# A change to a kernel

A Trainium2 kernel in raw Bass. Each change is traced through the code before it is run; then its result is given, and at the end why.

## The inputs

The reference program's inputs, by name, type and shape:

~~~text
L0_attn_x: float32 [4, 1024, 256]
L0_attn_Wq: float32 [2048, 256]
L0_attn_Wk: float32 [512, 256]
L0_attn_Wv: float32 [512, 256]
L0_attn_Wo: float32 [256, 2048]
L0_ffn_gate_w: float32 [256, 64]
L0_ffn_bias: float32 [64]
L0_ffn_w_gate: float32 [64, 256, 96]
L0_ffn_w_up: float32 [64, 256, 96]
L0_ffn_w_down: float32 [64, 96, 256]
L0_ffn_ws_gate: float32 [256, 96]
L0_ffn_ws_up: float32 [256, 96]
L0_ffn_ws_down: float32 [96, 256]
~~~

## The kernel

This version passes the check below. Parts that the changes do not touch are left out, as marked.

~~~python
from contextlib import ExitStack
import numpy as np
import concourse.bass as bass
from concourse import mybir
F32 = mybir.dt.float32
F32R = mybir.dt.float32r
BF16 = mybir.dt.bfloat16
I32 = mybir.dt.int32
ALU = mybir.AluOpType
ACT = mybir.ActivationFunctionType
AX = mybir.AxisListType
P = 128
B, SEQ, HID = 4, 1024, 256
HEADS, KV_HEADS, HD = 16, 4, 128
GROUP = HEADS // KV_HEADS
NT = SEQ // P
NC = HID // P
EPS = 1e-5
NEG = -1e30
WA = NC * 4 * HD
WB = NC * 2 * HD
WO = GROUP * HID
WPACK = WA + WB + WO
MACROS_PER_GROUP = NT // 2
GROUPS = B * KV_HEADS
# ... lines 26 to 32 stand in the diff
    return NT - 1 - m
def row_tile(r):
    m = (r // 8) % MACROS_PER_GROUP
    return big_tile(m) if r % 8 < GROUP else m
def row_chunks(r):
    blocks = row_tile(r) + 1
    return [(first, min(4, blocks - first)) for first in range(0, blocks, 4)]
CHUNKS_BEFORE = [0]
for _r in range(ROWS):
    CHUNKS_BEFORE.append(CHUNKS_BEFORE[-1] + len(row_chunks(_r)))
def part_blocks(p):
    return row_tile(4 * p) + 1
# ... lines 45 to 50 left out
    if s >= 0 and e == 2 and m8 + 1 < MACROS:
        return [("q", m8 + 1, 0)]
    return []
def after_transposes(s):
    if s < 0:
        return []
    macro, e = divmod(s, 8)
    g, m = divmod(macro, MACROS_PER_GROUP)
    b = g // KV_HEADS
    there = macro < MACROS
    out = []
    if e == 4 and macro + 1 < MACROS:
# ... lines 63 to 70 stand in the diff
        out.append(("k" if m < 2 else "v", g + 1, m % 2))
    return out
def units_at(s):
    return before_transposes(s) + after_transposes(s)
FIRST_UNITS = [("xt", 0, u) for u in range(4)] + [("k", 0, 0), ("k", 0, 1), ("q", 0, 0), ("q", 0, 1), ("v", 0, 0), ("v", 0, 1)]
def misc_uses():
    order = list(FIRST_UNITS)
    for s in range(ROW_STEPS):
        order += [u for u in units_at(s) if u[0] != "av"]
    return order
MISC_ORDER = misc_uses()
# ... lines 82 to 88 stand in the diff
        def sb(name, shape, dt=F32):
            return ctx.enter_context(nc.sbuf_tensor(name, shape, dt))
        def sem(name):
            return ctx.enter_context(nc.semaphore(name))
        ident = sb("ident", [P, P])
        ident_bf = sb("ident_bf", [P, P], BF16)
        mask_bf = sb("mask_bf", [P, P], BF16)
        cosT = sb("cosT", [P, NT, P])
        sinT = sb("sinT", [P, NT, P])
        xT = sb("xT", [P, 2, 2, NC, NT, P], F32R)
        raw_kv = sb("raw_kv", [P, NC, 2 * HD])
        raw_q = sb("raw_q", [P, 2, NC, 2 * HD])
        raw_o = sb("raw_o", [P, GROUP, HID])
        w_kv = sb("w_kv", [P, 2, NC, 2 * HD], F32R)
        w_q = sb("w_q", [P, 2, 2, NC, 2 * HD], F32R)
        w_o = sb("w_o", [P, 2, GROUP, HID], F32R)
        q = sb("q", [P, 2, 2, GROUP, 2, P], F32R)
        kT = sb("kT", [P, 2, 2, SEQ], F32R)
        v = sb("v", [P, 2, 2, NT, HD], F32R)
        probs = sb("probs", [P, 3, SEQ])
        pT = sb("pT", [P, 2, PSLOTS, GROUP, P], F32R)
        avT = sb("avT", [P, 2, GROUP, P], F32R)
        y = sb("y", [P, NT, HID])
        xw = sb("xw", [P, NT, HID])
        xb = sb("xb", [P, NT, HID])
# ... lines 114 to 116 left out
        row_sum = sb("row_sum", [P, 16])
        inv_sum = sb("inv_sum", [P, 16])
        stats, mv = sb("stats", [P, NT, 6]), sb("mv", [P, NT, 2])
        var, rstd, newton = sb("var", [P, NT]), sb("rstd", [P, NT]), sb("newton", [P, NT])
        s_ps = ctx.enter_context(nc.psum_tensor("s_ps", [P, 2, SEQ], F32))
        t_ps = [ctx.enter_context(nc.psum_tensor(f"t_ps{i}", [P, 512], F32)) for i in range(2)]
        av_ps = ctx.enter_context(nc.psum_tensor("av_ps", [P, 512], F32))
        misc_ps = ctx.enter_context(nc.psum_tensor("misc_ps", [P, 512], F32))
        ident_in, tables_in, masks_in = sem("ident_in"), sem("tables_in"), sem("masks_in")
        table_ready, table_read = sem("table_ready"), sem("table_read")
        zeroed, zeros_out = sem("zeroed"), sem("zeros_out")
        kv_in, q_in, o_in = sem("kv_in"), sem("q_in"), sem("o_in")
        kv_hi, kv_lo, wq_hi, wq_lo, o_hi, o_lo = (sem(n) for n in ("kv_hi", "kv_lo", "wq_hi", "wq_lo", "o_hi", "o_lo"))
        xt_ready, xt_hi, xt_lo = sem("xt_ready"), sem("xt_hi"), sem("xt_lo")
        qk_ready, cos_done, swap_done, sin_done, rope_done = (sem(n) for n in ("qk_ready", "cos_done", "swap_done", "sin_done", "rope_done"))
# ... lines 132 to 138 stand in the diff
        chain, settle, rstd_ready, applied = sem("norm_chain"), sem("stats_settled"), sem("rstd_ready"), sem("applied")
        xw_in, xb_in, x1_done, x1_out, x2_out = (sem(n) for n in ("xw_in", "xb_in", "x1_done", "x1_out", "x2_out"))
        block = ctx.enter_context(nc.Block())
        def tiles(a):
            return a.rearrange("(t p) n -> p t n", p=P)
        def pair(a, m):
            return a[:, m:NT - m:NT - 1 - 2 * m]
        def norms_before(kind, b):
            order = [("x", 0)]
            for n in range(B):
                order += ([("x", n + 1)] if n + 1 < B else []) + [("y", n), ("x1", n)]
            return order.index((kind, b))
        def norm_at(s):
            b, at = divmod(s, BATCH_STEPS)
            for first, kind, of in ((Y_NORM, "y", b - 1), (X1_NORM, "x1", b - 1), (X_NORM, "x", b + 1)):
                if 0 <= of < B and first <= at < first + STAT_STAGES + 8:
                    return kind, of, at - first
            return None
        @block.sync
        def _(sp):
            sp.dma_start(ident[:], consts["ident"]).then_inc(ident_in, 16)
            sp.dma_start(xw[:], tiles(x[0])).then_inc(xw_in, 16)
            sp.dma_start(probs[:, 0], consts["cos"].rearrange("p t d -> p (t d)")).then_inc(tables_in, 16)
            sp.dma_start(probs[:, 1], consts["sin"].rearrange("p t d -> p (t d)")).then_inc(tables_in, 16)
            def weights(group):
                g = group % KV_HEADS
# ... lines 165 to 176 left out
            def finished(b):
# ... lines 178 to 180 left out
                sp.dma_start(tiles(rows[b * SEQ:(b + 1) * SEQ, 0:HID]), xw[:]).then_inc(x2_out, 16)
# ... lines 182 to 185 left out
            for group in range(1, GROUPS):
                weights(group)
                b = group // KV_HEADS
                if group % KV_HEADS == 2:
                    if b >= 1:
# ... lines 191 to 193 left out
                        sp.wait_ge(x2_out, 16 * b)
                    else:
                        sp.wait_ge(xt_ready, 4)
                    if b + 1 < B:
                        sp.dma_start(xw[:], tiles(x[b + 1])).then_inc(xw_in, 16)
            finished(B - 1)
            sp.wait_ge(x1_out, 16 * B)
            sp.wait_ge(x2_out, 16 * B)
        @block.tensor
        def _(pe):
            def begin_misc(unit):
                if not MISC_AT[unit]:
                    pe.wait_ge(table_read, 4)
                    return
                kind, of, n = MISC_ORDER[MISC_AT[unit] - 1]
                if kind == "xt":
                    pe.wait_ge(xt_lo, 4 * of + n + 1)
                elif kind in "qk":
                    pe.wait_ge(swap_done, ROPE_AT[kind, of, n] + 1)
# ... lines 213 to 219 stand in the diff
                begin_misc(("xt", b, u))
                for i in range(4):
                    last = pe.transpose(misc_ps[:, i * P:(i + 1) * P], xw[:, 4 * half + i, c * P:(c + 1) * P], ident[:])
                last.then_inc(xt_ready, 1)
            PASSES = [(c, a, s) for c in range(NC) for a, s in ((0, 0), (0, 1), (1, 0))]
            def project_q(macro, half):
                g, m = divmod(macro, MACROS_PER_GROUP)
                b = g // KV_HEADS
                begin_misc(("q", macro, half))
                pe.wait_ge(xt_lo, 4 * (b + 1))
                pe.wait_ge(wq_lo, g + 1)
                for h in range(2):
                    for n, (c, a, s) in enumerate(PASSES):
                        last = pe.matmul(misc_ps[:, h * 256:(h + 1) * 256], w_q[:, s, half, c, h * HD:(h + 1) * HD],
                                         pair(xT[:, b % 2, a, c], m), start=(n == 0), stop=(n == len(PASSES) - 1))
                last.then_inc(qk_ready, 1)
            def project_k(g, u):
                b = g // KV_HEADS
                begin_misc(("k", g, u))
                pe.wait_ge(xt_lo, 4 * (b + 1))
                pe.wait_ge(kv_lo, g + 1)
                for n, (c, a, s) in enumerate(PASSES):
                    last = pe.matmul(misc_ps[:], w_kv[:, s, c, 0:HD], xT[:, b % 2, a, c, 4 * u:4 * u + 4],
                                     start=(n == 0), stop=(n == len(PASSES) - 1))
                last.then_inc(qk_ready, 1)
            def project_v(g, u):
                b = g // KV_HEADS
                begin_misc(("v", g, u))
                pe.wait_ge(xt_lo, 4 * (b + 1))
                pe.wait_ge(kv_lo, g + 1)
                for t in range(4):
                    for n, (c, a, s) in enumerate(PASSES):
                        last = pe.matmul(misc_ps[:, t * HD:(t + 1) * HD], xT[:, b % 2, a, c, 4 * u + t], w_kv[:, s, c, HD:2 * HD],
                                         start=(n == 0), stop=(n == len(PASSES) - 1))
                last.then_inc(v_ready, 1)
            def scores(r):
                macro, e = divmod(r, 8)
                g, h, big = macro // MACROS_PER_GROUP, e % 4, e < 4
                if r >= 2:
                    pe.wait_ge(exp_done, r - 1)
                if big and h % 2 == 0:
                    pe.wait_ge(qk_lo, ROPE_AT["q", macro, h // 2] + 1)
                if macro % MACROS_PER_GROUP == 0 and e == 0:
                    pe.wait_ge(qk_lo, ROPE_AT["k", g, 1] + 1)
                width = (row_tile(r) + 1) * P
                for lo in range(0, width, 512):
                    hi = min(width, lo + 512)
                    out = s_ps[:, r % 2, lo:hi]
                    for n, (a, s) in enumerate(((0, 0), (0, 1), (1, 0))):
                        if n == 2 and hi == width:
                            pe.matmul(s_ps[:, r % 2, width - P:width], ident_bf[:], mask_bf[:], start=False, stop=False)
# ... lines 271 to 277 stand in the diff
                        pe.wait_ge(t_lo, n - 1)
                    for j in range(count):
                        last = pe.transpose(t_ps[n % 2][:, j * P:(j + 1) * P], probs[:, r % 3, (first + j) * P:(first + j + 1) * P], ident[:])
                    last.then_inc(t_ready, 1)
            def attend(p, half):
                g = p // 8
                blocks = part_blocks(p)
                middle = (blocks + 1) // 2
                begin, end = ((0, middle), (middle, blocks), (0, blocks))[half]
                if begin == 0:
                    pe.wait_ge(t_lo, CHUNKS_BEFORE[4 * p + 4])
                    pe.wait_ge(v_lo, V_AT["v", g, 1] + 1)
                    if p:
                        pe.wait_ge(av_lo, p)
                for j in range(begin, end):
                    for n, (a, s) in enumerate(((0, 0), (0, 1), (1, 0))):
                        last = pe.matmul(av_ps[:], v[:, g % 2, a, j], pT[:, s, part_slot(p) + j],
# ... lines 295 to 309 stand in the diff
                    transpose_x(of, n)
                elif kind == "q":
                    project_q(of, n)
                elif kind == "k":
                    project_k(of, n)
                elif kind == "v":
                    project_v(of, n)
# ... lines 317 to 323 stand in the diff
                if n >= 1:
                    pe.wait_ge(table_read, n)
                for i in range(4):
                    t = 4 * (n % 2) + i
                    last = pe.transpose(misc_ps[:, i * P:(i + 1) * P], probs[:, n // 2, t * P:(t + 1) * P], ident[:])
                last.then_inc(table_ready, 1)
            for u in FIRST_UNITS:
                unit(*u)
            pe.wait_ge(masks_in, 32)
            for s in range(-1, ROW_STEPS):
                if s + 1 < ROWS:
# ... lines 335 to 337 left out
                if 1 <= s <= ROWS:
                    transpose_probs(s - 1)
                for u in after_transposes(s):
                    unit(*u)
        @block.vector
        def _(dve):
            link = Links(dve, chain, 0, 0)
            def norm_stage(kind, b, i):
                src = xb if kind == "x1" else xw
                if i == 0:
# ... lines 348 to 354 stand in the diff
                    for t in (2 * i, 2 * i + 1):
                        last = dve.bn_stats(stats[:, t], src[:, t])
                    if i == 3:
                        link(last)
                        dve.sem_inc(settle, 1)
                elif i == 4:
                    if norms_before(kind, b):
                        dve.wait_ge(applied, 8 * norms_before(kind, b))
                    for t in range(NT):
                        last = dve.bn_aggr(mv[:, t], stats[:, t])
                    link(last)
                elif i == 5:
                    link(dve.tensor_scalar(var[:], mv[:, :, 1], EPS, None, ALU.add))
                    link(dve.tensor_scalar(rstd[:].bitcast(I32), var[:].bitcast(I32), 1, None, ALU.arith_shift_right))
                    link(dve.tensor_scalar(rstd[:].bitcast(I32), rstd[:].bitcast(I32), -1.0, float(0x5F3759DF), ALU.mult, ALU.add))
                elif i < 9:
# ... lines 371 to 374 left out
            def x_low(b, u):
# ... lines 376 to 378 left out
                dve.tensor_tensor(lo, misc_ps[:].rearrange("p (t n) -> p t n", n=P), hi.bitcast(F32), ALU.subtract).then_inc(xt_lo, 1)
            def rope_cos(kind, of, half):
# ... lines 381 to 386 left out
                    shape = lambda a: a.rearrange("p (h t n) -> p h t n", h=2, t=2)
                else:
                    table = cosT[:, 4 * half:4 * half + 4]
                    shape = lambda a: a.rearrange("p (t n) -> p t n", n=P)
                dve.tensor_tensor(shape(rope_c[:, n % 2]), shape(misc_ps[:]), table, ALU.mult).then_inc(cos_done, 1)
            def v_low(g, u):
                n = V_AT["v", g, u]
                dve.wait_ge(v_hi, n + 1)
                hi, lo = (v[:, g % 2, s, 4 * u:4 * u + 4] for s in range(2))
                dve.tensor_tensor(lo, misc_ps[:].rearrange("p (t n) -> p t n", n=HD), hi.bitcast(F32), ALU.subtract).then_inc(v_lo, 1)
# ... lines 397 to 405 stand in the diff
                    n = CHUNKS_BEFORE[r] + u
                    dve.wait_ge(t_hi, n + 1)
                    hi, lo = (pT[:, s, slot + first:slot + first + count, r % 4] for s in range(2))
                    dve.tensor_tensor(lo, t_ps[n % 2][:, 0:count * P].rearrange("p (j n) -> p j n", n=P),
                                      hi.bitcast(F32), ALU.subtract).then_inc(t_lo, 1)
# ... lines 411 to 432 stand in the diff
                elif kind in "qk":
                    rope_cos(kind, of, n)
                elif kind == "v":
# ... lines 436 to 444 stand in the diff
            for i in range(STAT_STAGES):
                norm_stage("x", 0, i)
# ... lines 447 to 454 stand in the diff
                    probs_low(s - 1)
                for u in units_at(s):
                    unit(*u)
                norm = norm_at(s)
                if norm and norm[2] < STAT_STAGES:
                    norm_stage(*norm)
            for s in range(ROW_STEPS, B * BATCH_STEPS + X_NORM):
                norm = norm_at(s)
                if norm and norm[2] < STAT_STAGES:
                    norm_stage(*norm)
        @block.scalar
        def _(act):
            def x_high(b, u):
                c, half = u % NC, u // NC
                act.wait_ge(xt_ready, 4 * b + u + 1)
# ... lines 470 to 472 left out
                act.activation(xT[:, b % 2, 0, c, 4 * half:4 * half + 4], misc_ps[:].rearrange("p (t n) -> p t n", n=P), ACT.Copy).then_inc(xt_hi, 1)
            def rope_swap(kind, of, half):
                n = ROPE_AT[kind, of, half]
                act.wait_ge(cos_done, n + 1)
                act.activation(rope_s[0:64, n % 2], misc_ps[64:128], ACT.Copy)
                act.activation(rope_s[64:128, n % 2], misc_ps[0:64], ACT.Copy).then_inc(swap_done, 1)
# ... lines 479 to 490 left out
            def v_high(g, u):
# ... lines 492 to 494 left out
                act.activation(v[:, g % 2, 0, 4 * u:4 * u + 4], misc_ps[:].rearrange("p (t n) -> p t n", n=HD), ACT.Copy).then_inc(v_hi, 1)
            def exponentials(r):
                width = (row_tile(r) + 1) * P
# ... lines 498 to 502 left out
                act.activation(probs[:, r % 3, 0:width], s_ps[:, r % 2, 0:width], ACT.Exp, bias=neg_max[:, r % 16:r % 16 + 1],
                               accum_out=row_sum[:, r % 16:r % 16 + 1]).then_inc(exp_done, 1)
            def probs_high(r):
                p = r // 4
                slot = part_slot(p)
                if r % 4 == 0 and p - p % 2 > 0:
                    act.wait_ge(av_ready, p - p % 2)
                for u, (first, count) in enumerate(row_chunks(r)):
                    n = CHUNKS_BEFORE[r] + u
                    act.wait_ge(t_ready, n + 1)
                    act.activation(pT[:, 0, slot + first:slot + first + count, r % 4],
                                   t_ps[n % 2][:, 0:count * P].rearrange("p (j n) -> p j n", n=P), ACT.Copy).then_inc(t_hi, 1)
# ... lines 515 to 521 stand in the diff
                if g:
                    act.wait_ge(v_ready, 2 * g)
                act.activation(w_kv[:, 0], raw_kv[:], ACT.Copy).then_inc(kv_hi, 1)
            def split_q(g):
                act.wait_ge(q_in, 32 * (g + 1))
                if g:
                    act.wait_ge(qk_ready, ROPE_AT["q", 4 * g - 1, 1] + 1)
                act.activation(w_q[:, 0], raw_q[:], ACT.Copy).then_inc(wq_hi, 1)
# ... lines 530 to 536 stand in the diff
                    x_high(of, n)
                elif kind in "qk":
                    rope_swap(kind, of, n)
                elif kind == "v":
                    v_high(of, n)
                elif kind == "av" and n:
                    attended_high(of)
            split_kv(0)
            split_q(0)
            for n in range(2):
                act.wait_ge(table_ready, 2 + n + 1)
                act.activation(sinT[0:64, 4 * n:4 * n + 4], misc_ps[64:128].rearrange("p (t n) -> p t n", n=P), ACT.Copy)
                act.activation(sinT[64:128, 4 * n:4 * n + 4], misc_ps[0:64].rearrange("p (t n) -> p t n", n=P), ACT.Copy).then_inc(table_read, 1)
# ... lines 550 to 554 left out
            for s in range(-1, ROW_STEPS):
                if 1 <= s <= ROWS:
                    probs_high(s - 1)
                if s + 1 < ROWS:
# ... lines 559 to 561 left out
                for u in units_at(s - 2):
                    if u[0] in "qk":
                        rope_high(*u)
                macro, e = divmod(s, 8)
                g, m = divmod(macro, MACROS_PER_GROUP)
                if s >= 0 and g + 1 < GROUPS:
                    if (m, e) == (0, 1):
                        split_kv(g + 1)
                    if (m, e) == (2, 6):
                        split_q(g + 1)
                if 1 <= g < GROUPS and (m, e) == (0, 5):
# ... lines 573 to 582 stand in the diff
                    table = pair(sinT, of % MACROS_PER_GROUP).unsqueeze(1).broadcast_to([P, 2, 2, P])
                    at = rope_s[:, n % 2].rearrange("p (h t n) -> p h t n", h=2, t=2)
                else:
                    table = sinT[:, 4 * half:4 * half + 4]
                    at = rope_s[:, n % 2].rearrange("p (t n) -> p t n", n=P)
                pool.wait_ge(swap_done, n + 1)
                pool.tensor_tensor(at, at, table, ALU.mult).then_inc(sin_done, 1)
                pool.wait_ge(sin_done, n + 1)
                pool.tensor_tensor(rope_c[:, n % 2], rope_c[:, n % 2], rope_s[:, n % 2], ALU.add).then_inc(rope_done, 1)
            def rope_low(kind, of, half):
                n = ROPE_AT[kind, of, half]
                pool.wait_ge(qk_hi, n + 1)
                if kind == "q":
                    hi, lo = (q[:, of % 2, s, 2 * half:2 * half + 2] for s in range(2))
                    src = rope_c[:, n % 2].rearrange("p (h t n) -> p h t n", h=2, t=2)
                else:
                    hi, lo = (kT[:, of % 2, s, 512 * half:512 * half + 512] for s in range(2))
                    src = rope_c[:, n % 2]
                pool.tensor_tensor(lo, src, hi.bitcast(F32), ALU.subtract).then_inc(qk_lo, 1)
# ... lines 602 to 608 left out
            def split_o(g):
                pool.wait_ge(o_hi, g + 1)
                pool.tensor_tensor(w_o[:, 1], raw_o[:], w_o[:, 0].bitcast(F32), ALU.subtract).then_inc(o_lo, 1)
            def apply(kind, b, i):
                n = norms_before(kind, b)
                pool.wait_ge(rstd_ready, n + 1)
                src = xb if kind == "x1" else xw
                for t in (2 * i, 2 * i + 1):
                    if kind == "x1" and t == 0:
                        pool.wait_ge(x1_done, 4 * (b + 1))
                    pool.tensor_scalar(xw[:, t], src[:, t], mv[:, t, 0:1], rstd[:, t:t + 1], ALU.subtract, ALU.mult).then_inc(applied, 1)
            def residual(b, i):
# ... lines 621 to 623 left out
                pool.tensor_tensor(xb[:, 2 * i:2 * i + 2], xb[:, 2 * i:2 * i + 2], xw[:, 2 * i:2 * i + 2], ALU.add).then_inc(x1_done, 1)
            def norm_stage(kind, b, i):
# ... lines 626 to 631 left out
                elif i < 4:
# ... lines 633 to 638 left out
            pool.wait_ge(zeroed, 1)
            flat = y[:].rearrange("p t n -> p (t n)")
            pool.dma_start(rows[TOKENS:], flat[0:TRASH, 0:HID + EXPERTS]).then_inc(zeros_out, 16)
            pool.dma_start(sums[0][TOKENS:], flat[0:TRASH, 0:HID]).then_inc(zeros_out, 16)
            pool.dma_start(sums[1][TOKENS:], flat[0:TRASH, 0:HID]).then_inc(zeros_out, 16)
            for b in range(B):
                pool.dma_start(sums[1][b * SEQ:(b + 1) * SEQ].rearrange("(p t) n -> p (t n)", p=P), flat).then_inc(zeros_out, 16)
            for u in FIRST_UNITS:
                if u[0] in "qk":
                    rope_add(*u)
# ... lines 649 to 656 stand in the diff
                for u in units_at(s - 1):
                    if u[0] in "qk":
                        rope_add(*u)
                macro, e = divmod(s, 8)
                g, m = divmod(macro, MACROS_PER_GROUP)
                if s >= 0 and g + 1 < GROUPS:
                    if (m, e) == (0, 1):
                        split_kv(g + 1)
                    if (m, e) == (2, 6):
                        split_q(g + 1)
                if 1 <= g < GROUPS and (m, e) == (0, 5):
# ... lines 668 to 671 left out
            for s in range(ROW_STEPS, B * BATCH_STEPS + X_NORM):
# ... lines 673 to 675 left out
            pool.wait_ge(zeros_out, 16 * (B + 3))
# ... lines 677 to 681 left out
TOKENS = B * SEQ
BLOCKS = EXPERTS * SLOTS // P
ROW = HID + EXPERTS
# ... lines 685 to 693 left out
def newton_step(dve, link, var, guess, a):
    link(dve.tensor_tensor(a[:], guess[:], guess[:], ALU.mult))
    link(dve.tensor_tensor(a[:], a[:], var[:], ALU.mult))
    link(dve.tensor_scalar(a[:], a[:], -0.5, 1.5, ALU.mult, ALU.add))
    link(dve.tensor_tensor(guess[:], guess[:], a[:], ALU.mult))
def layer_norm(dve, link, out, src, tmp, settled):
    stats, mv, var, guess, a = tmp
    tiles = src.shape[1]
    for t in range(tiles):
        last = dve.bn_stats(stats[:, t], src[:, t])
# ... lines 704 to 706 left out
        last = dve.bn_aggr(mv[:, t], stats[:, t])
    link(last)
    link(dve.tensor_scalar(var[:], mv[:, :, 1], EPS, None, ALU.add))
    link(dve.tensor_scalar(guess[:].bitcast(I32), var[:].bitcast(I32), 1, None, ALU.arith_shift_right))
    link(dve.tensor_scalar(guess[:].bitcast(I32), guess[:].bitcast(I32), -1.0, float(0x5F3759DF), ALU.mult, ALU.add))
    for _ in range(RSQRT_STEPS):
        newton_step(dve, link, var, guess, a)
    for t in range(tiles):
        last = dve.tensor_scalar(out[:, t], src[:, t], mv[:, t, 0:1], guess[:, t:t + 1], ALU.subtract, ALU.mult)
    link(last)
def route(nc, consts, rows, y_rows, slot_info):
    with ExitStack() as ctx:
        def sb(name, shape, dt=F32):
            return ctx.enter_context(nc.sbuf_tensor("r_" + name, shape, dt))
        def sem(name):
            return ctx.enter_context(nc.semaphore("r_" + name))
        def psum(name):
            return ctx.enter_context(nc.psum_tensor("r_" + name, [P, 512], F32))
# ... lines 725 to 730 left out
        token = sb("token", [P, B * NT * 4], BF16)
# ... lines 732 to 734 left out
        ws_down = sb("ws_down", [FF, HID])
        x2 = sb("x2", [P, NT, HID])
# ... lines 737 to 748 left out
        before = sb("before", [P, EXPERTS])
# ... lines 750 to 755 left out
        y_s = sb("y_s", [P, NT, HID])
# ... lines 757 to 760 left out
        first_in, late_in = sem("first_in"), sem("late_in")
        x2_in, row_out, y_out = sem("x2_in"), sem("row_out"), sem("y_out")
        select_chain, place_chain = sem("select_chain"), sem("place_chain")
        zeroed, waited = sem("zeroed"), sem("waited")
        row_done, t_ready, t_read = sem("row_done"), sem("t_ready"), sem("t_read")
        logits_ready, tanh_done = sem("logits_ready"), sem("tanh_done")
        selected_done, count_ready, hot_done, hot_used = sem("selected_done"), sem("count_ready"), sem("hot_done"), sem("hot_used")
        gate_ready, up_ready, gate_tanh, h_done, down_ready, down_read = (
            sem(n) for n in ("gate_ready", "up_ready", "gate_tanh", "h_done", "down_ready", "down_read"))
        info_read, info_out = sem("info_read"), sem("info_out")
# ... lines 771 to 777 left out
        def batch_rows(table, b):
            at = slice(b * SEQ, (b + 1) * SEQ) if isinstance(b, int) else bass.ds(b * SEQ, SEQ)
            return table[at]
        tiles = lambda a: a.rearrange("(t p) n -> p t n", p=P)
        def program(eng, begin, place, rest):
            begin(0)
            rest(0)
            with eng.Fori(0, B - 1) as b:
# ... lines 786 to 788 left out
            place(B - 1)
        @block.sync
        def _(sp):
            def load(b):
                sp.dma_start(x2[:], tiles(batch_rows(rows, b)[:, 0:HID])).then_inc(x2_in, 16)
            def store(b):
# ... lines 795 to 797 left out
                sp.dma_start(tiles(batch_rows(rows, b)[:, HID:ROW]), row_w[:]).then_inc(row_out, 16)
# ... lines 799 to 803 left out
            with sp.Fori(0, B - 1) as b:
# ... lines 805 to 807 left out
            store(B - 1)
            sp.wait_ge(info_read, 1)
            sp.dma_start(slot_info, info[:]).then_inc(info_out, 16)
            for s, n in ((row_out, B), (y_out, B), (info_out, 1)):
                sp.wait_ge(s, 16 * n)
        @block.vector
        def _(dve):
            def settled():
                dve.sem_inc(waited, 1)
            def shared(b, link, half):
                cols = slice(512 * half, 512 * half + 512)
                dve.wait_ge(gate_tanh, b * HALVES + half + 1)
                link(dve.scalar_tensor_tensor(act_s[:, cols], th_s[:, cols], 1.0, gate_ps[0:FF], ALU.add, ALU.mult))
# ... lines 821 to 823 left out
                dve.scalar_tensor_tensor(h_s[:, cols], act_s[:, cols], 0.5, up_ps[0:FF], ALU.mult, ALU.mult).then_inc(h_done, 1)
            def select(b):
                link = Links(dve, select_chain, b, SELECT_LINKS)
                dve.wait_ge(tanh_done, b + 1)
                link(dve.tensor_scalar(score[:], th[:], 0.5, 0.5, ALU.mult, ALU.add))
                link(dve.tensor_tensor(biased[:], score[:], bias[:].unsqueeze(1).broadcast_to([P, NT, EXPERTS]), ALU.add))
# ... lines 830 to 840 left out
                link(dve.tensor_tensor(group_score[:], hi3[:], lo3[:], ALU.add))
# ... lines 842 to 849 left out
                link(dve.tensor_tensor(at_least[:], at_least[:], lower[:].unsqueeze(1).broadcast_to([P, NT, 64]), ALU.mult))
                link(dve.tensor_tensor(at_least[:], at_least[:], above[:], ALU.add))
                link(dve.tensor_reduce(group_rank[:].rearrange("p (t g) -> p t g", t=NT), square(at_least), AX.X, ALU.add))
                link(dve.tensor_scalar(group_rank[:], group_rank[:], TOP_GROUPS - 0.5, NEG, ALU.is_gt, ALU.mult))
                link(dve.tensor_tensor(masked[:].rearrange("p t (g n) -> p (t g) n", g=GROUPS_R), v8,
                                       group_rank[:].unsqueeze(2).broadcast_to([P, NT * GROUPS_R, 8]), ALU.add))
# ... lines 856 to 867 left out
                link(dve.tensor_tensor(weight[:], score[:], selected[:], ALU.mult))
                link(dve.tensor_reduce(weight_sum[:], weight[:], AX.X, ALU.add))
                link(dve.reciprocal(weight_inv[:], weight_sum[:]))
                link(dve.tensor_scalar(weight_inv[:], weight_inv[:], SCALE, None, ALU.mult))
                if later(b):
                    dve.wait_ge(row_out, b * 16)
                dve.tensor_tensor(row_w[:], weight[:], weight_inv[:].unsqueeze(2).broadcast_to([P, NT, EXPERTS]),
                                  ALU.mult).then_inc(row_done, 1)
                assert link.n == SELECT_LINKS, link.n
            def place(b):
                link = Links(dve, place_chain, b, PLACE_LINKS)
                link(dve.tensor_scalar(taken[:], selected[:], -4096.0, 4096.0, ALU.mult, ALU.add))
                dve.wait_ge(count_ready, b + 1)
                dve.tensor_tensor(position[:], count_ps[:].rearrange("p (t e) -> p t e", t=NT), taken[:], ALU.add)
                link(dve.tensor_reduce(here[:], selected[:].rearrange("p t e -> p e t"), AX.X, ALU.add))
                link(dve.tensor_tensor(before[:], before[:], here[:], ALU.add))
# ... lines 884 to 897 left out
            with dve.Fori(0, B - 1) as b:
# ... lines 899 to 901 left out
            place(B - 1)
            dve.wait_ge(hot_used, B * NT)
            dve.tensor_copy(info[:], info_ps[:, 0:BLOCKS * 3].rearrange("p (n k) -> p n k", k=3)).then_inc(info_read, 1)
        @block.scalar
        def _(act):
            def begin(b):
# ... lines 908 to 912 left out
                act.activation(th[:], logit_ps[:].rearrange("p (t e) -> p t e", t=NT), ACT.Tanh, scale=0.5).then_inc(tanh_done, 1)
            def rest(b):
                for half in range(HALVES):
                    act.wait_ge(gate_ready, b * HALVES + half + 1)
                    act.activation(th_s[:, 512 * half:512 * half + 512], gate_ps[0:FF], ACT.Tanh, scale=0.5).then_inc(gate_tanh, 1)
# ... lines 918 to 924 left out
        def _(pe):
# ... lines 926 to 940 left out
            def place(b):
                for t in range(NT):
                    pe.wait_ge(hot_done, b * NT + t + 1)
                    for n in range(BLOCKS):
                        at = b * (4 * NT) + 4 * t
                        last = pe.matmul(info_ps[:, 3 * n:3 * n + 3], one_hot[:, t % 2, 2 * n:2 * n + 2].rearrange("p c e -> p (c e)"),
                                         token[:, at:at + 3] if isinstance(b, int) else token[:, bass.ds(at, 3)],
                                         start=False, stop=True, skip_group_check=True)
                    last.then_inc(hot_used, 1)
            def rest(b):
                for half in range(HALVES):
                    cols = slice(512 * half, 512 * half + 512)
# ... lines 953 to 958 left out
                for u in range(D_UNITS):
# ... lines 960 to 962 left out
                    for i in range(2):
                        t = 2 * u + i
                        last = pe.matmul(down_ps[:, i * HID:(i + 1) * HID], h_s[:, t * P:(t + 1) * P], ws_down[:], start=True, stop=True)
# ... lines 966 to 979 left out
def experts(nc, consts, rows, slot_info, slot_rows, slot_weights, expert_w, sums):
    with ExitStack() as ctx:
        def sb(name, shape, dt=F32):
            return ctx.enter_context(nc.sbuf_tensor("e_" + name, shape, dt))
        def sem(name):
            return ctx.enter_context(nc.semaphore("e_" + name))
        def psum(name):
            return ctx.enter_context(nc.psum_tensor("e_" + name, [P, 512], F32))
        TURN = 8
        N_TURNS = EXPERTS // TURN
        PACK_IN, PACK = 2 * NC * FF, 2 * NC * FF + HID
# ... lines 991 to 1000 left out
        by_slot_ready, by_slot_done = sem("by_slot_ready"), sem("by_slot_done")
# ... lines 1002 to 1005 left out
        w_down = sb("w_down", [FF, 2, TURN, HID])
        th, a, h = (sb(n, [FF, TURN * SLOTS]) for n in ("th", "a", "h"))
        y = sb("y", [SLOTS, 2, TURN, HID])
# ... lines 1009 to 1011 left out
        consts_in, chain = sem("consts_in"), sem("chain")
        row_ready, w_ready, slots_out, dest_in = sem("row_ready"), sem("w_ready"), sem("slots_out"), sem("dest_in")
        gathered_in = [sem(f"gathered_in{i}") for i in range(BLOCKS // GATHERS)]
        wi_in = [sem(f"wi_in{i}") for i in range(2)]
        wd_in = [sem(f"wd_in{i}") for i in range(2)]
        t_ready, t_read = sem("t_ready"), sem("t_read")
        gate_ready, up_ready, tanh_done, h_done, y_ready, y_read = (
            sem(n) for n in ("gate_ready", "up_ready", "tanh_done", "h_done", "y_ready", "y_read"))
        added = [sem(f"added{i}") for i in range(2)]
# ... lines 1021 to 1027 left out
        def _(sp):
            for dst, src in ((ident, consts["ident"]), (diag, consts["diag"]), (trash, consts["trash"]), (info, slot_info)):
                sp.dma_start(dst[:], src).then_inc(consts_in, 16)
# ... lines 1031 to 1048 left out
        def _(pool):
# ... lines 1050 to 1054 left out
            for e in range(EXPERTS):
# ... lines 1056 to 1059 left out
                pool.indirect_dma_start(sums[e % 2], bass.IndirectOffsetOnAxis(dest[:, e:e + 1], 0), y[:, (e // TURN) % 2, e % TURN], None,
                                        bounds_check=TOKENS + TRASH - 1, compute_op=ALU.add).then_inc(added[e % 2], 16)
# ... lines 1062 to 1064 left out
        def _(dve):
            link = Links(dve, chain, 0, 0)
            dve.wait_ge(consts_in, 4 * 16)
            link(dve.scalar_tensor_tensor(row_f[:], info[:, :, 1], float(P), info[:, :, 0], ALU.mult, ALU.add))
            link(dve.tensor_tensor(row_f[:], row_f[:], trash[:], ALU.subtract))
            link(dve.tensor_tensor(row_f[:], row_f[:], info[:, :, 2], ALU.mult))
            link(dve.tensor_tensor(row_f[:], row_f[:], trash[:], ALU.add))
# ... lines 1072 to 1076 left out
            link(dve.tensor_tensor(own_w[:], gathered[:, :, HID:ROW], diag[:].unsqueeze(1).broadcast_to([P, BLOCKS, EXPERTS]), ALU.mult))
            dve.tensor_reduce(w_slot[:], own_w[:], AX.X, ALU.add).then_inc(w_ready, 1)
            dve.wait_ge(by_slot_ready, 2)
            dve.tensor_copy(w_by_slot[:], up_ps[0:BLOCKS, 0:P]).then_inc(by_slot_done, 1)
            def hidden(i):
                dve.wait_ge(tanh_done, i + 1)
                dve.scalar_tensor_tensor(a[:], th[:], 1.0, gate_ps[0:FF, 0:TURN * SLOTS], ALU.add, ALU.mult).then_inc(chain, 1)
# ... lines 1084 to 1087 left out
                dve.scalar_tensor_tensor(h[:], a[:], 0.5, up_ps[0:FF, 0:TURN * SLOTS], ALU.mult, ALU.mult).then_inc(h_done, 1)
# ... lines 1089 to 1092 left out
        def _(act):
# ... lines 1094 to 1099 left out
            def two_turns(i):
                for parity in range(2):
# ... lines 1102 to 1104 left out
                    act.activation(th[:], gate_ps[0:FF, 0:TURN * SLOTS], ACT.Tanh, scale=0.5).then_inc(tanh_done, 1)
# ... lines 1106 to 1108 left out
                    for u in range(TURN // 2):
                        act.wait_ge(y_ready, i * TURN + parity * (TURN // 2) + u + 1)
                        for q in range(2):
                            last = act.activation(y[:, parity, 2 * u + q], y_ps[u % 2][0:SLOTS, q * HID:(q + 1) * HID], ACT.Copy,
                                                  scale=column(w_dest, i * (2 * TURN) + parity * TURN + 2 * u + q))
# ... lines 1114 to 1118 left out
        def _(pe):
# ... lines 1120 to 1135 left out
            def two_turns(i):
                for parity in range(2):
# ... lines 1138 to 1150 left out
                    for u in range(TURN // 2):
                        if later(i) or parity or u >= 2:
                            pe.wait_ge(y_read, i * TURN + parity * (TURN // 2) + u - 1)
                        for q in range(2):
                            e = 2 * u + q
                            last = pe.matmul(y_ps[u % 2][0:SLOTS, q * HID:(q + 1) * HID], h[:, e * SLOTS:(e + 1) * SLOTS],
# ... lines 1157 to 1161 left out
def finish(nc, x1_rows, sums, out):
    with ExitStack() as ctx:
        def sb(name, shape, dt=F32):
            return ctx.enter_context(nc.sbuf_tensor("f_" + name, shape, dt))
        def sem(name):
            return ctx.enter_context(nc.semaphore("f_" + name))
        x1, m0, m1 = (sb(n, [P, B, NT, HID]) for n in ("x1", "m0", "m1"))
        tmp = (sb("stats", [P, NT, 6]), sb("mv", [P, NT, 2]), sb("var", [P, NT]), sb("guess", [P, NT]), sb("newton", [P, NT]))
        loaded = [sem(f"loaded{b}") for b in range(B)]
        summed, chain, done, stored = sem("summed"), sem("chain"), sem("done"), sem("stored")
# ... lines 1172 to 1174 left out
        def _(sp):
            for b in range(B):
# ... lines 1177 to 1179 left out
            for b in range(B):
                sp.wait_ge(done, b + 1)
                sp.dma_start(out[b].rearrange("(t p) n -> p t n", p=P), x1[:, b]).then_inc(stored, 16)
            sp.wait_ge(stored, 16 * B)
        @block.gpsimd
        def _(pool):
            for b in range(B):
                pool.wait_ge(loaded[b], 48)
                pool.tensor_tensor(m0[:, b], m0[:, b], m1[:, b], ALU.add).then_inc(summed, 1)
        @block.vector
        def _(dve):
            link = Links(dve, chain, 0, 0)
            for b in range(B):
                dve.wait_ge(summed, b + 1)
                layer_norm(dve, link, m0[:, b], m0[:, b], tmp, lambda: None)
                dve.tensor_tensor(x1[:, b], x1[:, b], m0[:, b], ALU.add).then_inc(done, 1)
def build(nc, args, out):
    x, wpack = args["x"], args["wpack"]
    x1_rows = nc.dram_tensor("x1_rows", (B, P, NT, HID), F32).ap()
    rows = nc.dram_tensor("rows", (TOKENS + TRASH, ROW), F32).ap()
    sums = [nc.dram_tensor(f"sums{i}", (TOKENS + TRASH, HID), F32).ap() for i in range(2)]
# ... lines 1201 to 1207 left out
def lay_out(inputs):
    f = lambda n: np.asarray(inputs[n])
    wq, wk, wv, wo = (f("L0_attn_" + n) for n in ("Wq", "Wk", "Wv", "Wo"))
    def halves(w):
        return w.reshape(-1, HD // 2, 2, HID).transpose(0, 2, 1, 3).reshape(-1, HD, HID)
    q, k, v_ = halves(wq), halves(wk), wv.reshape(KV_HEADS, HD, HID)
    packs = []
    for g in range(KV_HEADS):
        a = np.stack([k[g], v_[g], q[4 * g], q[4 * g + 1]])
        b = q[4 * g + 2:4 * g + 4]
        at = a.reshape(-1, NC, P).transpose(2, 1, 0).reshape(P, -1)
        bt = b.reshape(-1, NC, P).transpose(2, 1, 0).reshape(P, -1)
        o = wo[:, 512 * g:512 * g + 512].reshape(HID, GROUP, HD).transpose(2, 1, 0).reshape(P, -1)
        packs.append(np.concatenate([at, bt, o], 1))
# ... lines 1222 to 1239 left out
    w_down = np.concatenate([g("w_down"), np.zeros((EXPERTS, P - FF, HID), np.float32)], 1)
# ... lines 1241 to 1246 left out
    p, t = np.meshgrid(np.arange(P), np.arange(B * NT), indexing="ij")
# ... lines 1248 to 1252 left out
def kernel(**inputs):
# ... lines 1254 to 1259 left out
    out = nc.dram_tensor("out", (B, SEQ, HID), F32, kind="ExternalOutput").ap()
# ... lines 1261 to 1263 left out
~~~

## The check

Each version is built for the chip and then run in the instruction-level simulator with its race detector on. The run must end, and the outputs must be finite and agree with the reference within bounds. A version can fail by a data race, a semaphore race, a deadlock, NaN or inf, wrong values, a read of memory that it has not written, or a refusal by the build. The simulator fills memory that was never written with NaN and refuses most reads of bytes that still belong to an earlier tile.

## Change 1, to the kernel above

~~~diff
--- before.py
+++ after.py
@@ -26,7 +26,7 @@
 MACROS = GROUPS * MACROS_PER_GROUP
 ROWS = MACROS * 2 * GROUP
 PARTS = 2 * MACROS
-ROW_STEPS = ROWS + 4
+ROW_STEPS = ROWS + 6
 BATCH_STEPS = ROWS // B
 PSLOTS = NT + 1
 def big_tile(m):
@@ -63,8 +63,10 @@
         out.append(("q", macro + 1, 1))
     if e == 1 and there and g % KV_HEADS == 2 and b + 1 < B:
         out.append(("xt", b + 1, m))
-    if e in (0, 3) and macro >= 1:
-        out.append(("out", 2 * macro - 2 + e // 3, 0))
+    if e in (0, 1) and macro >= 1:
+        out.append(("out", 2 * macro - 2, e))
+    if e in (3, 5) and macro >= 1:
+        out.append(("out", 2 * macro - 1, (e - 3) // 2))
     if e in (5, 7) and there:
         out.append(("av", 2 * macro, (e - 5) // 2))
     if e == 6 and g + 1 < GROUPS:
@@ -82,7 +84,7 @@
 MISC_AT = {u: n for n, u in enumerate(MISC_ORDER)}
 ROPE_AT = {u: n for n, u in enumerate([u for u in MISC_ORDER if u[0] in "qk"])}
 V_AT = {u: n for n, u in enumerate([u for u in MISC_ORDER if u[0] == "v"])}
-Y_NORM, X1_NORM, X_NORM = 4, 21, 44
+Y_NORM, X1_NORM, X_NORM = 6, 23, 44
 STAT_STAGES = 9
 def attention(nc, consts, x, wpack, x1_rows, rows, sums):
     with ExitStack() as ctx:
@@ -132,7 +134,7 @@
         qk_hi, qk_lo = sem("qk_hi"), sem("qk_lo")
         v_ready, v_hi, v_lo = sem("v_ready"), sem("v_hi"), sem("v_lo")
         scores_ready, max_ready, exp_done = sem("scores_ready"), sem("max_ready"), sem("exp_done")
-        inv_ready, scaled = sem("inv_ready"), sem("scaled")
+        inv_ready, y_chain = sem("inv_ready"), sem("y_chain")
         t_ready, t_hi, t_lo = sem("t_ready"), sem("t_hi"), sem("t_lo")
         av_ready, av_hi, av_lo = sem("av_ready"), sem("av_hi"), sem("av_lo")
         out_ready, y_done = sem("out_ready"), sem("y_done")
@@ -213,7 +215,7 @@
                 elif kind == "v":
                     pe.wait_ge(v_lo, V_AT[kind, of, n] + 1)
                 else:
-                    pe.wait_ge(y_done, of + 1)
+                    pe.wait_ge(y_done, 2 * of + n + 1)
             def transpose_x(b, u):
                 c, half = u % NC, u // NC
                 pe.wait_ge(applied, 8 * norms_before("x", b) + 4 * half + 4)
@@ -271,7 +273,7 @@
                         last = pe.matmul(out, q[:, macro % 2, a, h, int(big)], kT[:, g % 2, s, lo:hi], start=(n == 0), stop=(n == 2))
                 last.then_inc(scores_ready, 1)
             def transpose_probs(r):
-                pe.wait_ge(scaled, r + 1)
+                pe.wait_ge(exp_done, r + 1)
                 for u, (first, count) in enumerate(row_chunks(r)):
                     n = CHUNKS_BEFORE[r] + u
                     if n >= 2:
@@ -295,15 +297,15 @@
                                          start=(j == 0 and n == 0), stop=(j == blocks - 1 and n == 2))
                 if end == blocks:
                     last.then_inc(av_ready, 1)
-            def output(p):
+            def output(p, half):
                 g = p // 8
-                begin_misc(("out", p, 0))
+                begin_misc(("out", p, half))
                 pe.wait_ge(av_lo, p + 1)
                 pe.wait_ge(o_lo, g + 1)
-                for h in range(GROUP):
+                for h in range(2):
                     for n, (a, s) in enumerate(((0, 0), (0, 1), (1, 0))):
-                        last = pe.matmul(misc_ps[:, 0:HID], avT[:, a, h], w_o[:, s, h], start=(h == 0 and n == 0),
-                                         stop=(h == GROUP - 1 and n == 2))
+                        last = pe.matmul(misc_ps[:, h * HID:(h + 1) * HID], avT[:, a, 2 * half + h], w_o[:, s, 2 * half + h],
+                                         start=(n == 0), stop=(n == 2))
                 last.then_inc(out_ready, 1)
             def unit(kind, of, n):
                 if kind == "xt":
@@ -317,7 +319,7 @@
                 elif kind == "av":
                     attend(of, n)
                 else:
-                    output(of)
+                    output(of, n)
             pe.wait_ge(ident_in, 16)
             pe.wait_ge(tables_in, 32)
             for n in range(4):
@@ -348,7 +350,7 @@
                     if kind == "x":
                         dve.wait_ge(xw_in, 16 * (b + 1))
                     elif kind == "y":
-                        dve.wait_ge(y_done, PARTS // B * (b + 1))
+                        dve.wait_ge(y_done, 2 * PARTS // B * (b + 1))
                     else:
                         dve.wait_ge(x1_done, 4 * (b + 1))
                 if i < 4:
@@ -397,9 +399,10 @@
             def row_max(r):
                 dve.wait_ge(scores_ready, r + 1)
                 dve.reduce_max(neg_max[:, r % 16:r % 16 + 1], s_ps[:, r % 2, 0:(row_tile(r) + 1) * P], AX.X, negate=True).then_inc(max_ready, 1)
-            def inverse(r):
-                dve.wait_ge(exp_done, r + 1)
-                dve.reciprocal(inv_sum[:, r % 16:r % 16 + 1], row_sum[:, r % 16:r % 16 + 1]).then_inc(inv_ready, 1)
+            def inverse(p):
+                at = slice(4 * p % 16, 4 * p % 16 + 4)
+                dve.wait_ge(exp_done, 4 * p + 4)
+                dve.reciprocal(inv_sum[:, at], row_sum[:, at]).then_inc(inv_ready, 1)
             def probs_low(r):
                 slot = part_slot(r // 4)
                 for u, (first, count) in enumerate(row_chunks(r)):
@@ -411,22 +414,32 @@
             def attended_low(p):
                 dve.wait_ge(av_hi, p + 1)
                 dve.tensor_tensor(avT[:, 1], av_ps[:].rearrange("p (h n) -> p h n", n=P), avT[:, 0].bitcast(F32), ALU.subtract).then_inc(av_lo, 1)
-            def add_output(p):
+            def add_output(p, half):
                 g, t = p // 8, row_tile(4 * p)
-                dve.wait_ge(out_ready, p + 1)
+                dve.wait_ge(out_ready, 2 * p + half + 1)
+                dve.wait_ge(inv_ready, p + 1)
                 if p == 0:
                     dve.wait_ge(zeros_out, 16 * (B + 3))
-                if g % KV_HEADS == 0:
-                    dve.tensor_copy(y[:, t], misc_ps[:, 0:HID]).then_inc(y_done, 1)
-                else:
-                    dve.wait_ge(y_done, p - 7)
-                    if g % KV_HEADS == KV_HEADS - 1 and p % 8 == 0:
-                        if g + 1 < GROUPS:
-                            dve.wait_ge(xt_ready, 4 * (g // KV_HEADS + 2))
-                        else:
-                            dve.wait_ge(x2_out, 16 * (B - 1))
-                    target = xw if g % KV_HEADS == KV_HEADS - 1 else y
-                    dve.tensor_tensor(target[:, t], misc_ps[:, 0:HID], y[:, t], ALU.add).then_inc(y_done, 1)
+                if half:
+                    dve.wait_ge(y_done, 2 * p + 1)
+                elif g % KV_HEADS:
+                    dve.wait_ge(y_done, 2 * p - 14)
+                if g % KV_HEADS == KV_HEADS - 1 and p % 8 == 0 and half:
+                    if g + 1 < GROUPS:
+                        dve.wait_ge(xt_ready, 4 * (g // KV_HEADS + 2))
+                    else:
+                        dve.wait_ge(x2_out, 16 * (B - 1))
+                for h in range(2):
+                    src = misc_ps[:, h * HID:(h + 1) * HID]
+                    inv = inv_sum[:, (4 * p + 2 * half + h) % 16:(4 * p + 2 * half + h) % 16 + 1]
+                    target = xw if g % KV_HEADS == KV_HEADS - 1 and half and h else y
+                    if h:
+                        dve.wait_ge(y_chain, 2 * p + half + 1)
+                    if g % KV_HEADS == 0 and half == 0 and h == 0:
+                        last = dve.tensor_scalar(y[:, t], src, inv, None, ALU.mult)
+                    else:
+                        last = dve.scalar_tensor_tensor(target[:, t], src, inv, y[:, t], ALU.mult, ALU.add)
+                    last.then_inc(y_done if h else y_chain, 1)
             def unit(kind, of, n):
                 if kind == "xt":
                     x_low(of, n)
@@ -436,9 +449,10 @@
                     v_low(of, n)
                 elif kind == "av":
                     if n:
+                        inverse(of)
                         attended_low(of)
                 else:
-                    add_output(of)
+                    add_output(of, n)
             for n in range(2):
                 dve.wait_ge(table_ready, n + 1)
                 dve.tensor_copy(cosT[:, 4 * n:4 * n + 4], misc_ps[:].rearrange("p (t n) -> p t n", n=P)).then_inc(table_read, 1)
@@ -447,8 +461,6 @@
             for u in FIRST_UNITS:
                 unit(*u)
             for s in range(-1, ROW_STEPS):
-                if 0 <= s < ROWS:
-                    inverse(s)
                 if s + 1 < ROWS:
                     row_max(s + 1)
                 if 1 <= s <= ROWS:
@@ -515,7 +527,7 @@
             def attended_high(p):
                 act.wait_ge(av_ready, p + 1)
                 if p:
-                    act.wait_ge(out_ready, p)
+                    act.wait_ge(out_ready, 2 * p)
                 act.activation(avT[:, 0], av_ps[:].rearrange("p (h n) -> p h n", n=P), ACT.Copy).then_inc(av_hi, 1)
             def split_kv(g):
                 act.wait_ge(kv_in, 16 * (g + 1))
@@ -530,7 +542,7 @@
             def split_o(g):
                 act.wait_ge(o_in, 16 * (g + 1))
                 if g:
-                    act.wait_ge(out_ready, 8 * g)
+                    act.wait_ge(out_ready, 16 * g)
                 act.activation(w_o[:, 0], raw_o[:], ACT.Copy).then_inc(o_hi, 1)
             def unit(kind, of, n):
                 if kind == "xt":
@@ -573,10 +585,6 @@
                     split_o(g)
         @block.gpsimd
         def _(pool):
-            def scale(r):
-                pool.wait_ge(inv_ready, r + 1)
-                at = probs[:, r % 3, 0:(row_tile(r) + 1) * P]
-                pool.tensor_scalar(at, at, inv_sum[:, r % 16:r % 16 + 1], None, ALU.mult).then_inc(scaled, 1)
             def rope_add(kind, of, half):
                 n = ROPE_AT[kind, of, half]
                 if kind == "q":
@@ -649,8 +657,6 @@
                     rope_low(*u)
             split_o(0)
             for s in range(-1, ROW_STEPS):
-                if 0 <= s < ROWS:
-                    scale(s)
                 for u in units_at(s - 3):
                     if u[0] in "qk":
                         rope_low(*u)
~~~

### Trace

1. The diff, in order:
   - ROW_STEPS becomes ROWS+6.
   - Each "out" unit becomes two halves, at e=0,1 for part 2·macro-2 and e=3,5 for part 2·macro-1.
   - Y_NORM and X1_NORM become 6 and 23.
   - Semaphore `scaled` goes and `y_chain` comes.
   - begin_misc waits y_done 2·of+n+1.
   - transpose_probs waits exp_done instead of scaled.
   - output(p, half) fills two 256-column regions of misc_ps.
   - The y norm waits 2·PARTS//B·(b+1).
   - inverse works per part, on four columns.
   - add_output scales by inv_sum while summing into y or xw.
   - ACT's out_ready waits double, in attended_high and split_o.
   - Pool's scale and its calls go.

2. Schedule constants. GROUPS=16, MACROS=64, ROWS=512, PARTS=128, BATCH_STEPS=128. The last step is 517, macro 64, e=5, which emits out(127,1). The guards `there`, `macro + 1 < MACROS` and `g + 1 < GROUPS` stop the other printed units there. The tail loop starts at s=518, where norm_at gives at=6, exactly Y_NORM. A norm lasts 9+8=17 steps: y uses 6..22, x1 uses 23..39, and x starts at 44. No stage is lost or doubled.

3. Misc bank turns. PE, DVE and MISC_ORDER all take units from the same functions. Macro 1: e=0 out(0,0), e=1 out(0,1), e=2 q(2,0), e=3 out(1,0), e=4 q(2,1), e=5 out(1,1), e=6 k(1,1). out(0,1) follows out(0,0) and waits y_done≥1; a unit following out(0,1) waits 2. Part 127 half 0 gives 255. DVE increments y_done once per half, at h=1, and y_done is the sum 2p+half+1. Is the h=0 read of misc_ps complete at that time? The h=1 instruction waits `y_chain, 2 * p + half + 1`, one increment per half from h=0, so yes. PE cannot enter the bank under a DVE read.

4. PSUM groups. In output, h=0 writes columns 0..255 and finishes its three matmuls before h=1 starts columns 256..511. The second start clears the bank's written bits but not the data, as the Trainium skill's PSUM page states, and h=0 accumulates nothing afterwards. Both regions fit the 2 KiB bank. `last` increments out_ready once per half: 2p+half+1 on DVE matches.

5. Operands. scalar_tensor_tensor takes misc_ps (PSUM), a [P,1] SBUF fp32 scalar and y (SBUF): one tensor from PSUM, which the PSUM page allows. Output is SBUF. The output matmul puts queries on partitions, as row_sum does, and column (4p+2·half+h)%16 belongs to row 4p+2·half+h, whose head is avT's 2·half+h. The reciprocal commutes with value and output projections, so the sum over four heads equals the former result. Unnormalised probabilities come from exp with the maximum as bias, so they stay finite, and the sum is at least about 1.

6. y dependencies. p=0: half 0, h=0 writes y[:,7] by tensor_scalar; h=1 waits y_chain 1 and adds; half 1 waits y_done 1. p=8 (g=1): the wait is 2·8-14=2, the end of part 0, which has the same tile because row_tile repeats with the group. For g%4==3, both instructions of half 0 and h=0 of half 1 write y, and the last writes xw from y: a complete sum. Could batch 1's first write y at p=32 race with the p=24 read? out_ready for p=32 follows PE's begin_misc, whose chain of consumer waits passes y_done of every earlier out. Ordered. The initial zero DMAs of y are covered at p=0 by zeros_out, in half 0, before any write.

7. xw. The target becomes xw only at half=1, h=1; the xt_ready or x2_out wait sits in half=1 for p%8==0, before it. For g=3 it waits xt_ready 8, batch 1's transposes, issued by step 64+24+1=89, before the first such write at step 96+8+1=105. The y norm waits 64·(b+1), and each batch has 32 parts of 2 increments: equal.

8. inverse. av half 1 of part 2·macro comes at e=7, where rows 8·macro..+3 have long had exp; it waits exp_done 4p+4. Columns are 4p%16..+4, at most 16. add_output waits inv_ready p+1, one increment per part in part order. For part 2·macro-1 the av step is in left-out lines, but attend must precede its output at e=3 in the passing version, and that place is unchanged.

9. Does exp overwrite row_sum too early? Row 16 reuses column 0. exp(16) needs its row maximum, which DVE issues at step 15; DVE issued inverse(0) at step 7 and waited inv_ready≥1 at step 8 in add_output(0,0). For the second part, rows 4..7 are reused by row 20, at DVE step 19, after add_output(1,0) at step 11. The left-out lines of exponentials should hold the max_ready wait; they cannot be read, and a wait there on inv_ready counted by rows would now stall. Nothing printed shows such a wait. inv_sum for part p+4 is rewritten after the y_done waits that cover part p's readers.

10. probs. Pool no longer touches it. PE waits exp_done r+1. Is the slot free for row r+3? ACT runs probs_high(s-1), which waits t_ready for row s-1, before the row s+1 exponential, which reuses row s-2's slot. The transpose has already completed. The former transitive order through scaled is not needed.

11. Deadlock test. attended_high(p) waits out_ready 2p, both halves of p-1. For even p at e=7, out(p-1,1) is at e=5. For odd p, out(p-1,1) is at e=1; even were av placed before transposes at e=1, PE's out needs only y_done from e=0 and av_lo p, both earlier. split_o(g) at macro 4g, e=5 waits out_ready 16g, meaning out(8g-1,1), issued in that same step. PE there needs swap_done of q(4g+1,1), done by ACT at e=4, av_lo 8g, and the transposes of row s-1, served by probs_high at the start of ACT's step. split_o comes after these on ACT, so no cycle forms. Pool's split_o follows o_hi, hence after all reads of w_o. k or v at e=6 waits y_done of out(·,1), done on DVE at e=5.

12. Weighing. Space shrinks or stays. Counts close at first, middle and last trips. The riskiest new access is the delayed read of row_sum in inverse against the exponential sixteen rows later, closed by `dve.wait_ge(inv_ready, p + 1)` ahead of the later row_max and max_ready. The residual doubt is a row-counted wait in unseen lines. The forecast is that the version passes.

Verdict before the run: it passes the check (chance of passing: 86 in 100).

### Result

The version deadlocked.

~~~text
DeadlockException: Deadlock detected!
simulate(): machine quiescent with 21 timeline(s) still parked — deadlock:
  core 0 I-15634: parked on SemWait { wait: SyncWait { sync_type: semaphore, id: 138, ant_name: Some("av_hi"), wait_mode: sem_ge_imm, wait_value: Some(16), wait_reg: None }, receive_overhead_ns: 7 }
  core 0 I-21384: parked on SemWait { wait: SyncWait { sync_type: semaphore, id: 140, ant_name: Some("out_ready"), wait_mode: sem_ge_imm, wait_value: Some(30), wait_reg: None }, receive_overhead_ns: 8 }
  core 0 I-2181: parked on SemWait { wait: SyncWait { sync_type: semaphore, id: 118, ant_name: Some("xt_lo"), wait_mode: sem_ge_imm, wait_value: Some(5), wait_reg: None }, receive_overhead_ns: 12 }
  core 0 I-25757: parked on SemWait { wait: SyncWait { sync_type: semaphore, id: 110, ant_name: Some("kv_hi"), wait_mode: sem_ge_imm, wait_value: Some(4), wait_reg: None }, receive_overhead_ns: 35 }
[cut]
~~~

## Trying a fix

The cut message shows `av_hi` 16, `out_ready` 30, `xt_lo` 5 and `kv_hi` 4. From the code, DVE is in `attended_low(15)`, ACT in `attended_high(15)`, PE in `begin_misc` behind `("xt", 1, 0)`, and Pool likely in `split_kv(3)`, held by ACT. The part 15 av unit likely stands in `before_transposes(65)`. After it, `after_transposes(65)` emits xt(1,0), then the new out(14,1). PE cannot start out(14,1) until DVE's `x_low`; DVE is still ahead of it, waiting for ACT; ACT waits `out_ready, 2 * p`, which out(14,1) completes. Moving half 1 to `e in (0, 1)`, behind xt, closed this cycle. A repair must issue out(14,1) before xt. Swapping the two appends does so on every engine and in `MISC_ORDER`, while `avT` keeps its guard. The halves at e=3 and 5 share no step with xt.

~~~diff
--- before.py
+++ after.py
@@ -62,8 +62,8 @@
     if e == 4 and macro + 1 < MACROS:
         out.append(("q", macro + 1, 1))
+    if e in (0, 1) and macro >= 1:
+        out.append(("out", 2 * macro - 2, e))
     if e == 1 and there and g % KV_HEADS == 2 and b + 1 < B:
         out.append(("xt", b + 1, m))
-    if e in (0, 1) and macro >= 1:
-        out.append(("out", 2 * macro - 2, e))
     if e in (3, 5) and macro >= 1:
         out.append(("out", 2 * macro - 1, (e - 3) // 2))
~~~

out(14,1) now follows out(14,0) and needs only `y_done` 29 from the step before, so `out_ready` reaches 30 and frees ACT, then DVE. The xt unit then waits `y_done` 30, which DVE supplies before `x_low`. Unit counts stay the same. Reaching step 65 also speaks against a hidden row-counted `inv_ready` wait. A fault in the later batches, around `xw` and the norms, could still show, but none is visible. A pass is likely. Chance of passing: 87 in 100.

The patched version passed the check.

The pass confirms that the swap ends this deadlock; no chip ran it. It cures the fault and keeps both halves, with xt now behind out(14,1) in its step. The place of part 15's av unit was a guess at left-out lines; the waits on `av_hi` 16 and `xt_lo` 5 agree with it, since DVE would not stand in `attended_low(15)` with `x_low` of xt(1,0) undone if xt came first. "A repair must issue out(14,1) before xt" is false: xt at e=0 would also break the cycle. "needs only `y_done` 29" omits `av_lo` 15 and `o_lo` 2.

## Why change 1 failed

The deciding rule comes from the code: in-order instruction streams with circular semaphore waits. Before change 1, the whole of out(14) was issued at e=0, so `act.wait_ge(out_ready, p)` was met a step before xt took the bank.

A chip would hang too, since the Trainium skill's page on debugging hangs lists unsatisfiable semaphore waits as a cause.

The trace in hindsight. Step 11 went wrong. It considered the right case, av placed before the transposes at e=1, then said "PE's out needs only y_done from e=0 and av_lo p, both earlier". That holds only where no xt unit stands ahead of the out unit in that step; in the patched version xt shares the step, behind out, and the cycle is gone.

Step 3 walked macro 1, which has no xt unit, so it never met an xt unit between the two halves of an output. Step 7 even computed xt's step 89 for m=3 but did not set it beside out at e=1. Running step 65 by hand on PE, DVE and ACT would have shown the cycle, which the patched version no longer has.

To carry over. When a unit that shares a bank is moved to another step and a wait is recounted to include it, list every unit of that step on all engines, including those emitted only in some groups. Check that the bank's previous user can finish without the new increment.
